# A change to a kernel

A Trainium2 kernel in Tile for eight cores. Each change is traced through the code before it is run; then its result is given, and at the end why.

## The inputs

From the reference program:

~~~python
kernel_name = 'mk_seq_postln_d2_jaxref_r8_0e98e3'
~~~

The reference program's inputs, by name, type and shape, before any split over the cores:

~~~text
L0_attn_x: bfloat16 [8, 256, 256]
L0_attn_w_qkv: bfloat16 [256, 768]
L0_attn_w_out: bfloat16 [256, 256]
L0_attn_ln_scale: bfloat16 [16]
L0_attn_ln_bias: bfloat16 [16]
L0_ffn_w_gate: bfloat16 [1024, 256]
L0_ffn_w_up: bfloat16 [1024, 256]
L0_ffn_w_down: bfloat16 [256, 1024]
L1_attn_wq: bfloat16 [256, 256]
L1_attn_wk: bfloat16 [256, 256]
L1_attn_wv: bfloat16 [256, 256]
L1_attn_wo: bfloat16 [256, 256]
L1_attn_rel_pos: bfloat16 [127, 8]
L1_ffn_router_w: bfloat16 [8, 256]
L1_ffn_w_gate: bfloat16 [8, 256, 176]
L1_ffn_w_up: bfloat16 [8, 256, 176]
L1_ffn_w_down: bfloat16 [8, 176, 256]
L1_ffn_sw_gate: bfloat16 [256, 704]
L1_ffn_sw_up: bfloat16 [256, 704]
L1_ffn_sw_down: bfloat16 [704, 256]
L1_ffn_shared_gate_w: bfloat16 [256]
~~~

## The kernel

This version passes the check below.

~~~python
from contextlib import ExitStack
import ml_dtypes
import numpy as np
import concourse.bass as bass
from concourse import mybir
from concourse.kernels.custom_comms.mesh import tile_mesh_allgather_device
_CORES = ("core_a", "core_b", "hbm")
BF = mybir.dt.bfloat16
F32 = mybir.dt.float32
ACT = mybir.ActivationFunctionType
ALU = mybir.AluOpType
AX = mybir.AxisListType
EPS = 1e-5
LIFT = 70.0
PHASE1 = """
p P 3 p P T p P 2 p P 6 p P a p P a A 3 a a a A A a A a A a A f D A A A f A T T f A A F f F f f q F q q F F F R Q 3 Q 2 Q
"""
PHASE2 = """
a a a a a a a a A a A a A a A a A a m A m A m m A m A m A m A m A m A M m M m M M m M m m M m m M M M M M M
"""
def input_shard_spec():
    return {"L0_attn_x": (_CORES, None, None)}
class _Table:
    def __init__(self):
        self.parts, self.off, self.pos = [], {}, 0
    def add(self, name, arr):
        arr = np.asarray(arr, np.float32)
        full = np.zeros((128, arr.shape[1]), np.float32)
        full[: arr.shape[0]] = arr
        self.parts.append(full)
        self.off[name] = (self.pos, arr.shape[0], arr.shape[1])
        self.pos += arr.shape[1]
    def data(self):
        return np.concatenate(self.parts, 1).astype(ml_dtypes.bfloat16)
def _tables():
    p = np.arange(128)
    d = p % 16
    early, late = _Table(), _Table()
    inv = 1.0 / 10000.0 ** (np.arange(0, 16, 2, dtype=np.float32) / 16)
    ang = np.arange(256, dtype=np.float32)[None, :] * inv[d % 8][:, None]
    early.add("cos", np.cos(ang))
    early.add("sin", np.where(d < 8, 1.0, -1.0)[:, None] * np.sin(ang))
    blk = (p[:, None] // 16 == p[None, :] // 16) / 16.0
    cen = np.eye(128) - blk
    early.add("center", cen)
    early.add("centerp", cen[np.where(d < 8, p + 8, p - 8)])
    early.add("mean", blk)
    early.add("ident", np.eye(128))
    early.add("ident2", 2 * np.eye(128))
    early.add("rep16", np.arange(16)[:, None] == d[None, :])
    early.add("mask2", np.stack([(p % 32) // 16 == v for v in range(2)], 1))
    early.add("mask4", np.stack([(p % 64) // 8 == v for v in range(4)], 1))
    early.add("sign", np.where(p % 64 < 32, 1.0, -1.0)[:, None])
    bound = np.stack([(p % 64 >= 32) & ((p % 32) // 8 == v) for v in range(4)], 1)
    early.add("bound", bound * -1.0 / np.sqrt(8.0) * (1 + 2.0**-7))
    sel = np.zeros((9, 256))
    sel[:8, :128] = np.arange(8)[:, None] == p[None, :] // 16
    sel[8, 128:] = 1
    late.add("sel", 0.5 * sel)
    src = np.clip(318 - np.arange(512), 0, 126)
    late.add("toep", np.arange(127)[:, None] == src[None, :])
    return early, late
def kernel(tc, ins, outs):
    nc = tc.nc
    pe, act, dve, pool = nc.tensor, nc.scalar, nc.vector, nc.gpsimd
    early, late = _tables()
    etab = nc.inline_tensor(early.data(), name="etab")
    ltab = nc.inline_tensor(late.data(), name="ltab")
    with ExitStack() as es:
        W = es.enter_context(tc.tile_pool(name="w", bufs=1))
        S = es.enter_context(tc.tile_pool(name="s", bufs=2))
        R2 = es.enter_context(tc.tile_pool(name="r2", bufs=3))
        R4 = es.enter_context(tc.tile_pool(name="r4", bufs=4))
        PC = es.enter_context(tc.tile_pool(name="pc", bufs=2, space=bass.MemoryType.PSUM))
        phase = es.enter_context(ExitStack())
        pools = {}
        def open_pools(**bufs):
            phase.close()
            for tag, n in bufs.items():
                pools[tag] = phase.enter_context(tc.tile_pool(name="p" + tag, bufs=n, space=bass.MemoryType.PSUM))
        def pa(name, dt=F32, n=1024):
            return pools["a"].tile([128, n], dt, name=name, tag="a")
        def pb(name, dt=F32, n=512):
            return pools["b"].tile([128, n], dt, name=name, tag="b")
        def pc_(name, dt=F32, n=512):
            return PC.tile([128, n], dt, name=name, tag="c")
        open_pools(z=1, b=5)
        pwz = pools["z"].tile([128, 512], F32, name="pwz")
        wz = W.tile([128, 512], BF, name="wz")
        dve.memset(wz[:], 0.0)
        for i in range(10):
            pe.matmul(pwz[:], lhsT=wz[:, 0:128], rhs=wz[:], start=True, stop=True)
        wqkv = W.tile([128, 2, 768], BF, name="wqkv")
        wqs = ins["L0_attn_w_qkv"].rearrange("(k p) e -> p k e", p=128)
        act.dma_start(out=wqkv[:, :, 0:512], in_=wqs[:, :, 0:512])
        xT = W.tile([128, 2, 256], BF, name="xT")
        nc.sync.dma_start_transpose(out=xT[:], in_=ins["L0_attn_x"][0, :, :])
        ct = W.tile([128, early.pos], BF, name="ct")
        nc.sync.dma_start(out=ct[:], in_=etab[:, :])
        act.dma_start(out=wqkv[:, :, 512:768], in_=wqs[:, :, 512:768])
        lnv = W.tile([16, 2], BF, name="lnv")
        act.dma_start(out=lnv[:, 0:1], in_=ins["L0_attn_ln_scale"].rearrange("(p o) -> p o", o=1))
        act.dma_start(out=lnv[:, 1:2], in_=ins["L0_attn_ln_bias"].rearrange("(p o) -> p o", o=1))
        relp = W.tile([127, 8], BF, name="relp")
        act.dma_start(out=relp[:], in_=ins["L1_attn_rel_pos"][:, :])
        lt = W.tile([128, late.pos], BF, name="lt")
        act.dma_start(out=lt[:], in_=ltab[:, :])
        act.preload_act_table_set("natural_log_exp_and_others")
        x = W.tile([128, 2, 256], BF, name="x")
        nc.sync.dma_start(out=x[:], in_=ins["L0_attn_x"].rearrange("o (t p) e -> p (o t) e", p=128))
        wout = W.tile([128, 2, 256], BF, name="wout")
        nc.sync.dma_start(out=wout[:], in_=ins["L0_attn_w_out"].rearrange("(k p) e -> p k e", p=128))
        wgT = W.tile([128, 2, 1024], BF, name="wgT")
        wuT = W.tile([128, 2, 1024], BF, name="wuT")
        wdT = W.tile([128, 8, 256], BF, name="wdT")
        waT = W.tile([128, 4, 2, 256], BF, name="waT")
        for sn, dst in (("L0_ffn_w_gate", wgT), ("L0_ffn_w_up", wuT), ("L0_ffn_w_down", wdT)):
            nc.sync.dma_start_transpose(out=dst[:], in_=ins[sn][:, :])
        for i, n in enumerate(("wq", "wk", "wv", "wo")):
            nc.sync.dma_start_transpose(out=waT[:, i, :, :], in_=ins["L1_attn_" + n][:, :])
        rsg = W.tile([9, 256], BF, name="rsg")
        nc.sync.dma_start(out=rsg[0:8, :], in_=ins["L1_ffn_router_w"][:, :])
        nc.sync.dma_start(out=rsg[8:9, :], in_=ins["L1_ffn_shared_gate_w"].rearrange("(o d) -> o d", o=1))
        wg1 = W.tile([128, 2, 2112], BF, name="wg1")
        wu1 = W.tile([128, 2, 2112], BF, name="wu1")
        for t, en, sn in ((wg1, "L1_ffn_w_gate", "L1_ffn_sw_gate"), (wu1, "L1_ffn_w_up", "L1_ffn_sw_up")):
            for k in range(2):
                nc.sync.dma_start(
                    out=t[:, k, 0:1408].rearrange("p (e i) -> p e i", e=8),
                    in_=ins[en][:, k * 128 : (k + 1) * 128, :].rearrange("e p i -> p e i"),
                )
            nc.sync.dma_start(out=t[:, :, 1408:2112], in_=ins[sn].rearrange("(k p) i -> p k i", p=128))
        wd1 = W.tile([128, 17, 256], BF, name="wd1")
        nc.sync.dma_start(
            out=wd1[:, 0:11, :],
            in_=ins["L1_ffn_w_down"].rearrange("e i h -> (e i) h").rearrange("(p c) h -> p c h", p=128),
        )
        nc.sync.dma_start(out=wd1[:, 11:16, :], in_=ins["L1_ffn_sw_down"][0:640, :].rearrange("(c p) h -> p c h", p=128))
        nc.sync.dma_start(out=wd1[0:64, 16, :], in_=ins["L1_ffn_sw_down"][640:704, :])
        def cst(name, a=0, b=None):
            tab, til = (early, ct) if name in early.off else (late, lt)
            o, rows, cols = tab.off[name]
            return til[0:rows, o + a : o + (cols if b is None else b)]
        ident = cst("ident")
        epsb = W.tile([128, 1], F32, name="epsb")
        dve.memset(epsb[:], EPS)
        lift = W.tile([128, 1], F32, name="lift")
        dve.memset(lift[:], LIFT)
        mhalf = W.tile([128, 1], F32, name="mhalf")
        dve.memset(mhalf[:], -0.5)
        va0 = W.tile([128, 2, 16, 17], BF, name="va0")
        pool.memset(va0[:], 1.0)
        va1 = W.tile([128, 2, 32, 9], BF, name="va1")
        pool.memset(va1[:], 1.0)
        one = W.tile([128, 128], F32, name="one")
        pool.memset(one[:], 1.0)
        msk = W.tile([128, 11], F32, name="msk")
        dve.tensor_copy(msk[:, 0:2], cst("mask2"))
        dve.tensor_scalar(msk[:, 2:6], cst("mask4"), float(1.0 / np.sqrt(8.0)), None, ALU.mult)
        dve.tensor_copy(msk[:, 6:10], cst("bound"))
        dve.tensor_copy(msk[:, 10:11], cst("sign"))
        def feat(src, dst, eng):
            ps = pb("ft", BF, 1024)
            for k in range(2):
                pe.transpose(ps[:, k * 128 : (k + 1) * 128], src[:, k * 128 : (k + 1) * 128], ident)
            v = ps[:, 0:256].rearrange("p (k t) -> p k t", k=2)
            if eng is act:
                act.copy(dst, v)
            else:
                eng.tensor_copy(dst, v)
        def ln_stats(src, eps=EPS):
            st = R2.tile([128, 6], F32, name="st")
            mv = R2.tile([128, 2], F32, name="mv")
            dve.bn_stats(st[:], src)
            dve.bn_aggr(mv[:], st[:])
            ve = R2.tile([128, 1], F32, name="ve")
            dve.tensor_scalar(ve[:], mv[:, 1:2], eps, None, ALU.add)
            rs = R2.tile([128, 1], F32, name="rs")
            pool.tensor_tensor(rs[:], ve[:], mhalf[:], ALU.pow)
            return mv, rs
        def ln_apply(src, stats, name):
            mv, rs = stats
            hi = S.tile([128, 256], BF, name=name)
            dve.tensor_scalar(hi[:], src, mv[:, 0:1], rs[:], ALU.subtract, ALU.mult)
            return hi
        def ln_rest(src, stats, hi, name):
            low = S.tile([128, 256], BF, name=name)
            dve.scalar_tensor_tensor(low[:], src, stats[1][:], hi[:], ALU.mult, ALU.subtract)
            return low
        def spin(n):
            for _ in range(n):
                pe.matmul(pwz[:], lhsT=wz[:, 0:128], rhs=wz[:], start=True, stop=True)
        def residual(ps, parts, lhs=None):
            for i, r in enumerate(parts):
                pe.matmul(ps, lhsT=ident if lhs is None else lhs, rhs=r, start=i == 0, stop=False, skip_group_check=True)
        x1s, x2s, x3s = {}, {}, {}
        lnc = W.tile([128, 2], F32, name="lnc")
        qn = W.tile([128, 2, 256], BF, name="qn")
        km = W.tile([128, 2, 2, 256], BF, name="km")
        def l0_project(t):
            tq = slice(t * 128, (t + 1) * 128)
            pp = pb("pp")
            for g in range(4):
                for k in range(2):
                    pe.matmul(pp[:, g * 128 : (g + 1) * 128], lhsT=wqkv[:, k, g * 128 : (g + 1) * 128], rhs=xT[:, k, tq], start=k == 0, stop=k == 1)
            ppv = pp[:].rearrange("p (g t) -> p g t", g=4)
            yield
            ra = R2.tile([128, 4, 128], BF, name="ra")
            rb = R2.tile([128, 4, 128], BF, name="rb")
            dve.tensor_tensor(ra[:], ppv, cst("cos")[:, tq].unsqueeze(1).broadcast_to([128, 4, 128]), ALU.mult)
            dve.tensor_tensor(rb[:], ppv, cst("sin")[:, tq].unsqueeze(1).broadcast_to([128, 4, 128]), ALU.mult)
            yield
            pc = pc_("pc")
            pe.matmul(pc[:], lhsT=cst("center"), rhs=ra[:].rearrange("p a b -> p (a b)"), start=True, stop=False)
            pe.matmul(pc[:], lhsT=cst("centerp"), rhs=rb[:].rearrange("p a b -> p (a b)"), start=False, stop=True)
            sq = R2.tile([128, 512], BF, name="sq")
            act.square(sq[:], pc[:])
            yield
            pvv = pb("pvv")
            pe.matmul(pvv[:], lhsT=cst("mean"), rhs=sq[:], start=True, stop=True)
            rstd = R2.tile([128, 512], F32, name="rstd")
            act.activation(rstd[:], pvv[:], ACT.Ln, bias=epsb[:])
            act.activation(rstd[:], rstd[:], ACT.Exp, scale=-0.5)
            yield
            tn = R2.tile([128, 512], F32, name="tn")
            dve.scalar_tensor_tensor(tn[:], pc[:], lnc[:, 0:1], rstd[:], ALU.mult, ALU.mult)
            act.activation(qn[:, :, tq], tn[:, 0:256].rearrange("p (a b) -> p a b", a=2), ACT.Identity, bias=lnc[:, 1:2])
            for v in range(2):
                dve.tensor_scalar(km[:, :, v, tq], tn[:, 256:512].rearrange("p (a b) -> p a b", a=2), lnc[:, 1:2], msk[:, v : v + 1], ALU.add, ALU.mult)
            yield
            pv = pb("pv")
            for k in range(2):
                pe.matmul(pv[:, 0:256], lhsT=xT[:, k, tq], rhs=wqkv[:, k, 512:768], start=k == 0, stop=k == 1)
            act.copy(va0[:, t, :, 0:16], pv[:, 0:256].rearrange("p (h d) -> p h d", d=16))
            yield
        def l0_attention(t):
            av = pc_("av")
            nk = t + 1
            hp = 4 // nk
            todo = []
            def scores(g0, X):
                tiles = [pb("sc0_%d" % i) for i in range(2)]
                heads = [[], []]
                for hh in range(hp):
                    g, v = (hh // 2, hh % 2) if t == 0 else (g0, hh)
                    for kc in range(nk):
                        for i in range(2):
                            r = 2 * X + i
                            rows = slice(32 * r, 32 * r + 32)
                            o = (hh * nk + kc) * 128
                            pe.matmul(
                                tiles[i][:, o : o + 128], lhsT=km[rows, g, v, kc * 128 : (kc + 1) * 128],
                                rhs=qn[rows, g, t * 128 : (t + 1) * 128], start=True, stop=True,
                            )
                            heads[i].append((g * 8 + 2 * r + v, kc, o))
                for i in range(2):
                    s2 = R2.tile([128, 512], F32, name="s2")
                    act.square(s2[:], tiles[i][:])
                    s4 = R4.tile([128, 512], BF, name="s4")
                    if t == 1 and i == 1 and X == 1:
                        act.square(s4[:], s2[:])
                    else:
                        dve.tensor_tensor(s4[:], s2[:], s2[:], ALU.mult)
                    s4v = s4[:].rearrange("p (n k c) -> p n k c", k=nk, c=128)[:, :, nk - 1, :]
                    pool.affine_select(s4v, s4v, [[0, 4 // nk], [1, 128]], ALU.is_ge, 0.0, base=0, channel_multiplier=-1)
                    todo.append((s4, heads[i]))
            def sums():
                for _ in range(2):
                    s4, heads = todo.pop(0)
                    for h, kc, o in sorted(heads):
                        pe.matmul(av[:, h * 17 : (h + 1) * 17], lhsT=s4[:, o : o + 128], rhs=va0[:, kc, h, :], start=kc == 0, stop=kc == nk - 1)
            pairs = [(g0, X) for g0 in range(nk) for X in range(2)]
            for i, p in enumerate(pairs):
                scores(*p)
                yield
                if t == 1 and i >= 1:
                    sums()
                    yield
            while todo:
                sums()
                yield
            avv = av[:, 0:272].rearrange("p (h d) -> p h d", d=17)
            rec = R2.tile([128, 16], F32, name="rec")
            dve.reciprocal(rec[:], avv[:, :, 16])
            at = R2.tile([128, 256], BF, name="at")
            dve.tensor_tensor(
                at[:].rearrange("p (h d) -> p h d", d=16), avv[:, :, 0:16], rec[:].unsqueeze(2).broadcast_to([128, 16, 16]), ALU.mult
            )
            yield
            atT = S.tile([128, 2, 128], BF, name="atT")
            feat(at, atT[:], act)
            po = pb("po")
            residual(po[:, 0:256], [x[:, t, :]])
            for k in range(2):
                pe.matmul(po[:, 0:256], lhsT=atT[:, k, :], rhs=wout[:, k, :], start=False, stop=k == 1, skip_group_check=True)
            yield
            st = ln_stats(po[:, 0:256])
            yield
            hi = ln_apply(po[:, 0:256], st, "x1")
            x1s[t] = hi, ln_rest(po[:, 0:256], st, hi, "x1l")
            yield
        rT = W.tile([128, 2, 9], BF, name="rT")
        def router_weights():
            prt = pb("prt", BF, 1024)
            for k in range(2):
                pe.transpose(prt[:, k * 16 : k * 16 + 9], rsg[:, k * 128 : (k + 1) * 128], ident[0:9, 0:9])
            dve.tensor_copy(rT[:], prt[:, 0:32].rearrange("p (k n) -> p k n", k=2)[:, :, 0:9])
            yield
        ebias = W.tile([128, 2, 256], BF, name="ebias")
        def bias_table():
            fcol = W.tile([127, 1], F32, name="fcol")
            dve.reduce_sum(fcol[:], relp[:], axis=AX.X)
            ff = W.tile([127, 128], F32, name="ff")
            dve.tensor_scalar(ff[:], one[0:127, :], fcol[:], 0.125, ALU.mult, ALU.mult)
            fhl = W.tile([127, 2, 128], BF, name="fhl")
            dve.tensor_copy(fhl[:, 0, :], ff[:])
            dve.tensor_tensor(fhl[:, 1, :], ff[:], fhl[:, 0, :], ALU.subtract)
            yield
            pt = pb("pt")
            for i in range(2):
                pe.matmul(pt[:], lhsT=fhl[:, i, :], rhs=cst("toep"), start=i == 0, stop=i == 1)
            yield
            nfmax = W.tile([128, 1], F32, name="nfmax")
            dve.tensor_reduce(nfmax[:], pt[:], AX.X, ALU.max, negate=True)
            skew = W.tile([128, 512], BF, name="skew")
            act.activation(skew[:], pt[:], ACT.Exp, bias=nfmax[:])
            skd = nc.dram_tensor("skew_dram", [129 * 512], BF, kind="Internal")
            nc.sync.dma_start(out=skd[0 : 128 * 512].rearrange("(p c) -> p c", c=512), in_=skew[:])
            for kc in range(2):
                st = 255 - kc * 128
                nc.sync.dma_start(
                    out=ebias[:, kc, :], in_=skd[st : st + 511 * 128].rearrange("(p c) -> p c", c=511)[:, 0:256]
                )
            yield
        def gated(weights, xt, chunks, P, out, pg, pu):
            for ps, w in ((pg, weights[0]), (pu, weights[1])):
                for i, c in enumerate(chunks):
                    for k in range(2):
                        pe.matmul(ps[0:P, i * 128 : (i + 1) * 128], lhsT=w[:, k, c], rhs=xt[:, k, :], start=k == 0, stop=k == 1)
            m = len(chunks) * 128
            th = R2.tile([128, 512], BF, name="th")
            act.activation(th[0:P, 0:m], pg[0:P, 0:m], ACT.Tanh, scale=0.5)
            w = R2.tile([128, 512], BF, name="gw")
            dve.scalar_tensor_tensor(w[0:P, 0:m], th[0:P, 0:m], 1.0, pg[0:P, 0:m], ALU.add, ALU.mult)
            dve.tensor_tensor(out, w[0:P, 0:m], pu[0:P, 0:m], ALU.mult)
        def l0_ffn(t):
            x1, x1l = x1s[t]
            x1T = S.tile([128, 2, 128], BF, name="x1T")
            feat(x1, x1T[:], dve)
            py = pc_("py")
            residual(py[:, 0:256], [x1[:], x1l[:]], cst("ident2"))
            h0 = S.tile([128, 8, 128], BF, name="h0")
            yield
            for c in range(0, 8, 4):
                pg, pu = pb("pg"), pb("pu")
                gated((wgT, wuT), x1T, [slice(i * 128, (i + 1) * 128) for i in range(c, c + 4)], 128, h0[:, c : c + 4, :].rearrange("p a b -> p (a b)"), pg, pu)
                yield
            for c in range(8):
                pe.matmul(py[:, 0:256], lhsT=h0[:, c, :], rhs=wdT[:, c, :], start=False, stop=c == 7, skip_group_check=True)
            yield
            st = ln_stats(py[:, 0:256], 4 * EPS)
            yield
            hi = ln_apply(py[:, 0:256], st, "x2")
            x2s[t] = hi, ln_rest(py[:, 0:256], st, hi, "x2l")
            yield
        qa = W.tile([128, 4, 256], BF, name="qa")
        kb = W.tile([128, 4, 256], BF, name="kb")
        km1 = W.tile([128, 4, 4, 256], BF, name="km1")
        kab = W.tile([128, 2, 4], F32, name="kab")
        kq = W.tile([128, 4], F32, name="kq")
        waD = W.tile([128, 2, 2, 512], BF, name="waD")
        def twice():
            for w in range(2):
                for k in range(2):
                    pool.tensor_copy(
                        waD[:, w, k, :].rearrange("p (a d b) -> p a d b", a=8, d=2),
                        waT[:, w, k, :].rearrange("p (a b) -> p a b", a=8).unsqueeze(2).broadcast_to([128, 8, 2, 32]),
                    )
            yield
        def l1_project(t):
            tq = slice(t * 128, (t + 1) * 128)
            x2T = S.tile([128, 2, 128], BF, name="x2T")
            feat(x2s[t][0], x2T[:], dve)
            yield
            ps = []
            for w in (1, 0):
                ps.append(pb("pkq%d" % w))
                for G in range(4):
                    for k in range(2):
                        pe.matmul(ps[-1][:, G * 128 : (G + 1) * 128], lhsT=waD[:, w, k, G * 128 : (G + 1) * 128], rhs=x2T[:, k, :], start=k == 0, stop=k == 1)
            pkv, pqv = [p[:].rearrange("p (g q) -> p g q", g=4) for p in ps]
            act.copy(kb[:, :, tq], pkv)
            dve.tensor_reduce(kab[:, t, :], pkv, AX.X, ALU.max, apply_absolute_value=True)
            qf = R2.tile([128, 4, 128], BF, name="qf")
            act.copy(qf[:], pqv)
            if t:
                dve.tensor_tensor(kab[:, 0, :], kab[:, 0, :], kab[:, 1, :], ALU.max)
                for a in (32, 96):
                    dve.tensor_copy(kq[a : a + 32, :], kab[a : a + 32, 0, :])
            else:
                dve.tensor_copy(kq[:], one[:, 0:4])
            yield
            pv1 = pb("pv1")
            for k in range(2):
                pe.matmul(pv1[:, 0:256], lhsT=x2T[:, k, :], rhs=waT[:, 2, k, :], start=k == 0, stop=k == 1)
            act.copy(va1[:, t, :, 0:8], pv1[:, 0:256].rearrange("p (h d) -> p h d", d=8))
            dve.scalar_tensor_tensor(qa[:, :, tq], qf[:], msk[:, 10:11], qf[:], ALU.mult, ALU.max)
            for j in range(4):
                dve.tensor_scalar(km1[:, j, :, tq], kb[:, :, tq], msk[:, 2 + j : 3 + j], msk[:, 6 + j : 7 + j], ALU.mult, ALU.add)
                if t and j < 2:
                    dve.tensor_scalar(qa[:, j, :], qa[:, j, :], kq[:, j : j + 1], None, ALU.mult)
            if t:
                for j in range(2, 4):
                    dve.tensor_scalar(qa[:, j, :], qa[:, j, :], kq[:, j : j + 1], None, ALU.mult)
            yield
        def l1_attention(t):
            x2, x2l = x2s[t]
            tq = slice(t * 128, (t + 1) * 128)
            av = pc_("av1")
            todo = []
            def scores(G, jp):
                ps = pa("sc1")
                heads = []
                for hh in range(2):
                    j = 2 * jp + hh
                    for kc in range(2):
                        for i in range(2):
                            rows = slice(64 * i, 64 * i + 64)
                            o = i * 512 + hh * 256
                            if kc == 0:
                                heads.append((8 * G + 4 * i + j, o))
                            pe.matmul(
                                ps[:, o + kc * 128 : o + (kc + 1) * 128], lhsT=km1[rows, j, G, kc * 128 : (kc + 1) * 128],
                                rhs=qa[rows, G, tq], start=True, stop=True,
                            )
                e = R4.tile([128, 1024], BF, name="e")
                act.activation(e[:], ps[:], ACT.Exp, bias=lift[:])
                ev = e[:].rearrange("p (n k q) -> p n k q", n=4, k=2)
                dve.tensor_tensor(ev, ev, ebias[:, :, tq].unsqueeze(1).broadcast_to([128, 4, 2, 128]), ALU.mult)
                todo.append((e, heads))
            def sums():
                e, heads = todo.pop(0)
                for h, o in heads:
                    for kc in range(2):
                        pe.matmul(
                            av[:, h * 9 : (h + 1) * 9], lhsT=e[:, o + kc * 128 : o + (kc + 1) * 128], rhs=va1[:, kc, h, :],
                            start=kc == 0, stop=kc == 1,
                        )
            for i in range(8):
                scores(i // 2, i % 2)
                if i > 1:
                    sums()
                yield
            sums()
            sums()
            yield
            avv = av[:, 0:288].rearrange("p (h d) -> p h d", d=9)
            rec = R2.tile([128, 32], F32, name="rec1")
            dve.tensor_scalar(rec[:], avv[:, :, 8], 1e-30, None, ALU.max)
            dve.reciprocal(rec[:], rec[:])
            at = R2.tile([128, 256], BF, name="at1")
            dve.tensor_tensor(
                at[:].rearrange("p (h d) -> p h d", d=8), avv[:, :, 0:8], rec[:].unsqueeze(2).broadcast_to([128, 32, 8]), ALU.mult
            )
            yield
            atT = S.tile([128, 2, 128], BF, name="at1T")
            feat(at, atT[:], dve)
            po = pb("po1")
            residual(po[:, 0:256], [x2[:], x2l[:]])
            for k in range(2):
                pe.matmul(po[:, 0:256], lhsT=atT[:, k, :], rhs=waT[:, 3, k, :], start=False, stop=k == 1, skip_group_check=True)
            yield
            st = ln_stats(po[:, 0:256])
            yield
            hi = ln_apply(po[:, 0:256], st, "x3")
            x3s[t] = hi, ln_rest(po[:, 0:256], st, hi, "x3l")
            yield
        def moe(t, wide):
            x3, x3l = x3s[t]
            x3T = S.tile([128, 2, 128], BF, name="x3T")
            feat(x3, x3T[:], dve)
            yield
            plg = pb("plg")
            for k in range(2):
                pe.matmul(plg[:, 0:9], lhsT=x3T[:, k, :], rhs=rT[:, k, :], start=k == 0, stop=k == 1)
            lg = R2.tile([128, 9], F32, name="lg")
            dve.tensor_copy(lg[:], plg[:, 0:9])
            mx = R2.tile([128, 8], F32, name="mx")
            dve.max(mx[:], lg[:, 0:8])
            nm = R2.tile([128, 1], F32, name="nm")
            dve.tensor_scalar(nm[:], mx[:, 0:1], -1.0, None, ALU.mult)
            ee = R2.tile([128, 9], F32, name="ee")
            act.activation(ee[:, 8:9], lg[:, 8:9], ACT.Tanh, scale=0.5)
            act.activation(ee[:, 0:8], lg[:, 0:8], ACT.Exp, bias=nm[:])
            yield
            me = R2.tile([128, 8], F32, name="me")
            dd = R2.tile([128, 1], F32, name="dd")
            cb = R2.tile([128, 9], BF, name="cb")
            dve.tensor_scalar(cb[:, 8:9], ee[:, 8:9], 0.5, 0.5, ALU.mult, ALU.add)
            dve.scalar_tensor_tensor(me[:], lg[:, 0:8], mx[:, 1:2], ee[:, 0:8], ALU.is_ge, ALU.mult, accum_out=dd[:])
            rd = R2.tile([128, 1], F32, name="rd")
            dve.reciprocal(rd[:], dd[:])
            dve.tensor_scalar(cb[:, 0:8], me[:], rd[:], None, ALU.mult)
            yield
            pct = pb("pct", BF, 1024)
            pe.transpose(pct[0:9, 0:128], cb[:], ident)
            combT = R2.tile([9, 128], BF, name="combT")
            dve.tensor_copy(combT[:], pct[0:9, 0:128])
            yield
            pcb = pb("pcb")
            for s in range(2):
                pe.matmul(pcb[:, s * 128 : (s + 1) * 128], lhsT=cst("sel", s * 128, (s + 1) * 128), rhs=combT[:], start=True, stop=True)
            cB = S.tile([128, 2, 128], BF, name="cB")
            act.copy(cB[:].rearrange("p a b -> p (a b)"), pcb[:, 0:256])
            yield
            pz = pc_("pz")
            residual(pz[:, 0:256], [x3[:], x3l[:]])
            hp = S.tile([128, 17, 128], BF, name="hp")
            h1 = S.tile([128, 17, 128], BF, name="h1")
            n = 4 if wide else 2
            late = []
            def scale(c0, m, P):
                for a, b, s in ((c0, min(c0 + m, 11), 0), (max(c0, 11), c0 + m, 1)):
                    if b > a:
                        eng = pool if t == 0 or c0 == 4 else dve
                        eng.tensor_tensor(
                            h1[0:P, a:b, :], hp[0:P, a:b, :], cB[0:P, s, :].unsqueeze(1).broadcast_to([P, b - a, 128]), ALU.mult
                        )
            def down(c0, m, P):
                for c in range(c0, c0 + m):
                    pe.matmul(pz[:, 0:256], lhsT=h1[0:P, c, :], rhs=wd1[0:P, c, :], start=False, stop=c == 16, skip_group_check=True)
            for c0 in range(0, 17, n):
                m = min(n, 16 - c0) if c0 < 16 else 1
                P = 128 if c0 < 16 else 64
                cols = [slice(c, 1408, 11) if c < 11 else slice(1408 + (c - 11) * 128, 1408 + (c - 11) * 128 + P) for c in range(c0, c0 + m)]
                if wide:
                    pg = pa("pg")
                    pg, pu = pg[:, 0:512], pg[:, 512:1024]
                else:
                    pg = pb("pgb")
                    pg, pu = pg[:, 0:256], pg[:, 256:512]
                gated((wg1, wu1), x3T, cols, P, hp[0:P, c0 : c0 + m, :].rearrange("p a b -> p (a b)"), pg, pu)
                scale(c0, m, P)
                if len(late) > (0 if wide else 1):
                    down(*late.pop(0))
                late.append((c0, m, P))
                yield
            while late:
                down(*late.pop(0))
            yield
            x4 = ln_apply(pz[:, 0:256], ln_stats(pz[:, 0:256]), "x4")
            every = W.tile([128, 8, 256], BF, name="every%d" % t)
            tile_mesh_allgather_device(tc, every[:], x4[:], "R p f -> S p R f", replica_groups=[list(range(8))])
            nc.sync.dma_start(out=outs[0].rearrange("r (t p) e -> p r t e", p=128)[:, :, t, :], in_=every[:])
            yield
        def run(make, text):
            live = {}
            for c in text.split():
                if c.isdigit():
                    spin(int(c))
                    continue
                if c not in live:
                    live[c] = make[c]()
                assert next(live[c], "end") != "end", c
            for c, g in live.items():
                assert next(g, "end") == "end", c
        ET = mybir.EngineType
        with tc.manual_schedule(engines={ET.PE, ET.Activation, ET.DVE, ET.Pool}):
            pln = pb("pln")
            pe.matmul(pln[:, 0:2], lhsT=cst("rep16"), rhs=lnv[:, :], start=True, stop=True)
            dve.tensor_copy(lnc[:], pln[:, 0:2])
            run(
                {
                    "p": lambda: l0_project(0), "P": lambda: l0_project(1), "a": lambda: l0_attention(0), "A": lambda: l0_attention(1),
                    "f": lambda: l0_ffn(0), "F": lambda: l0_ffn(1), "q": lambda: l1_project(0), "Q": lambda: l1_project(1),
                    "T": bias_table, "R": router_weights, "D": twice,
                },
                PHASE1,
            )
            open_pools(a=2, b=2)
            run(
                {
                    "a": lambda: l1_attention(0), "A": lambda: l1_attention(1), "m": lambda: moe(0, False), "M": lambda: moe(1, True),
                },
                PHASE2,
            )
~~~

## The check

Each version is built for the chip and then run in the instruction-level simulator with its race detector on. The run must end, and the outputs must be finite and agree with the reference within bounds. A version can fail by a data race, a semaphore race, a deadlock, NaN or inf, wrong values, a read of memory that it has not written, or a refusal by the build. The simulator fills memory that was never written with NaN and refuses most reads of bytes that still belong to an earlier tile. Tile gives a tile its slot at its first write; tiles of one tag take their slots in the order in which the code first writes them, while other ready work may be reordered; a deadlock over slots is found when the kernel is built. The race detector takes semaphore waits and drains, with what follows from them, as order. Queue order serves between TensorE's matmuls and transposes, except in the row-tile case below; on another engine it does not order a compute instruction's write after an earlier compute instruction's read, whatever the distance. It also counts as data races, when nothing orders them, two engines on one PSUM bank and 32-partition quadrant, reads included; two matmuls from different row tiles of one tiling mode into one bank and quadrant; and two Pool instructions in which different Q7 cores both read or both write the same 16 partitions, the cores being counted from each operand's start partition. A wait on an engine's compute instruction covers its earlier compute instructions. Most reads of SBUF or PSUM bytes last written under another tensor's name are refused, padding included.

## Change 1, to the kernel above

~~~diff
--- before.py
+++ after.py
@@ -13,7 +13,7 @@
 EPS = 1e-5
 LIFT = 70.0
 PHASE1 = """
-p P 3 p P T p P 2 p P 6 p P a p P a A 3 a a a A A a A a A a A f D A A A f A T T f A A F f F f f q F q q F F F R Q 3 Q 2 Q
+p P p P p P p P p P p P a a a A a a A A a A a A a A f D A A A T T T A f f A A F f f f q F F F q q F F R Q Q Q
 """
 PHASE2 = """
 a a a a a a a a A a A a A a A a A a m A m A m m A m A m A m A m A m A M m M m M M m M m m M m m M M M M M M
@@ -233,6 +233,7 @@
                 pe.matmul(pv[:, 0:256], lhsT=xT[:, k, tq], rhs=wqkv[:, k, 512:768], start=k == 0, stop=k == 1)
             act.copy(va0[:, t, :, 0:16], pv[:, 0:256].rearrange("p (h d) -> p h d", d=16))
             yield
+        masks = [None]
         def l0_attention(t):
             av = pc_("av")
             nk = t + 1
@@ -262,7 +263,7 @@
                     else:
                         dve.tensor_tensor(s4[:], s2[:], s2[:], ALU.mult)
                     s4v = s4[:].rearrange("p (n k c) -> p n k c", k=nk, c=128)[:, :, nk - 1, :]
-                    pool.affine_select(s4v, s4v, [[0, 4 // nk], [1, 128]], ALU.is_ge, 0.0, base=0, channel_multiplier=-1)
+                    masks[0] = pool.affine_select(s4v, s4v, [[0, 4 // nk], [1, 128]], ALU.is_ge, 0.0, base=0, channel_multiplier=-1)
                     todo.append((s4, heads[i]))
             def sums():
                 for _ in range(2):
@@ -372,10 +373,11 @@
         def twice():
             for w in range(2):
                 for k in range(2):
-                    pool.tensor_copy(
-                        waD[:, w, k, :].rearrange("p (a d b) -> p a d b", a=8, d=2),
-                        waT[:, w, k, :].rearrange("p (a b) -> p a b", a=8).unsqueeze(2).broadcast_to([128, 8, 2, 32]),
-                    )
+                    with tc.issue_after(masks[0].ins):
+                        pool.tensor_copy(
+                            waD[:, w, k, :].rearrange("p (a d b) -> p a d b", a=8, d=2),
+                            waT[:, w, k, :].rearrange("p (a b) -> p a b", a=8).unsqueeze(2).broadcast_to([128, 8, 2, 32]),
+                        )
             yield
         def l1_project(t):
             tq = slice(t * 128, (t + 1) * 128)
@@ -565,22 +567,21 @@
             for c, g in live.items():
                 assert next(g, "end") == "end", c
         ET = mybir.EngineType
-        with tc.manual_schedule(engines={ET.PE, ET.Activation, ET.DVE, ET.Pool}):
-            pln = pb("pln")
-            pe.matmul(pln[:, 0:2], lhsT=cst("rep16"), rhs=lnv[:, :], start=True, stop=True)
-            dve.tensor_copy(lnc[:], pln[:, 0:2])
-            run(
-                {
-                    "p": lambda: l0_project(0), "P": lambda: l0_project(1), "a": lambda: l0_attention(0), "A": lambda: l0_attention(1),
-                    "f": lambda: l0_ffn(0), "F": lambda: l0_ffn(1), "q": lambda: l1_project(0), "Q": lambda: l1_project(1),
-                    "T": bias_table, "R": router_weights, "D": twice,
-                },
-                PHASE1,
-            )
-            open_pools(a=2, b=2)
-            run(
-                {
-                    "a": lambda: l1_attention(0), "A": lambda: l1_attention(1), "m": lambda: moe(0, False), "M": lambda: moe(1, True),
-                },
-                PHASE2,
-            )
+        pln = pb("pln")
+        pe.matmul(pln[:, 0:2], lhsT=cst("rep16"), rhs=lnv[:, :], start=True, stop=True)
+        dve.tensor_copy(lnc[:], pln[:, 0:2])
+        run(
+            {
+                "p": lambda: l0_project(0), "P": lambda: l0_project(1), "a": lambda: l0_attention(0), "A": lambda: l0_attention(1),
+                "f": lambda: l0_ffn(0), "F": lambda: l0_ffn(1), "q": lambda: l1_project(0), "Q": lambda: l1_project(1),
+                "T": bias_table, "R": router_weights, "D": twice,
+            },
+            PHASE1,
+        )
+        open_pools(a=2, b=2)
+        run(
+            {
+                "a": lambda: l1_attention(0), "A": lambda: l1_attention(1), "m": lambda: moe(0, False), "M": lambda: moe(1, True),
+            },
+            PHASE2,
+        )
~~~

### Trace

1. Hunks in order.
 - `PHASE1`: new interleaving, and the digits (calls to `spin`, matmuls into `pwz`) are gone. Touches PSUM tags `b` (5 slots) and `c` (2), R2 (3), R4 `s4` (4), S (2).
 - `masks = [None]`, and `masks[0] = pool.affine_select(...)`: keeps the last mask instruction; operands unchanged.
 - `twice`: each of four Pool copies into `waD` is traced inside `tc.issue_after(masks[0].ins)`.
 - The tail: `tc.manual_schedule(...)` around both `run` calls is removed, so the four engines are ordered by the scheduler. Same calls, dedented.

2. Does each generator still end exactly? `run` asserts `next(live[c], "end") != "end"`, then "end" afterwards.
 - `l0_project` has 6 yields: 6 `p`, 6 `P`.
 - `l0_attention(0)`: `nk`=1, 2 scores + 2 sums + 4 = 8. The `a` count is 3+2+1+1+1 = 8.
 - `l0_attention(1)`: 4 scores, 3 sums inside the loop, 1 left over, 4 tail = 12. The `A` count is 1+2+1+1+1+3+1+2 = 12.
 - `l0_ffn`: 1+2+1+1+1 = 6; `f` is 1+2+3, `F` is 1+3+2.
 - `l1_project`: 3; `q` 1+2, `Q` 3. `T` 3, `R` 1, `D` 1.

 All asserts hold.

3. Are Python values set before use? `x1s[0]` is set in a8, and `f` first comes after a8 and A6. `x1s[1]` is set at A12, just before F1. `x2s[0]` is set at f6, then q1; `x2s[1]` at F6, then R and Q1. `masks[0]` at `D` holds the mask of A6 (the fourth `scores`), not None. `D` precedes q2, the first reader of `waD`. `ebias` is traced at T3, before phase 2.

4. R4 tag `s4`, 4 slots, two tiles per `scores`. By hand: a1 2, a2 4, a3 (`sums`) 2, A1 4, a4 2, a5, A2 4, A3 2, a6, A4 4, a7, A5 2, a8, A6 4, f1, D, A7 2, A8 0. The count touches 4 and never asks for a fifth.

5. PSUM `c`, 2 slots. `pc` of p and P: written at p3 and P3, last read at p5 and P5, so two. `av` of a: first written at a3, last read at a5. `av` of A: first written at A3, after a5, and read to A9. `py` of f: from f1 (after A6), so `av`+`py` = 2. F1 comes after A12, so the two `py` = 2 until f6. Never three.

6. PSUM `b`, 5 slots. `pp` is held across one yield for p and P: 2. `sc0_0` and `sc0_1` are read in the same step. `po` is held from a6 to a8 while A4 and A5 run; A4's score pair makes 3. `po` of A is held from A10 to A12 with `pg` and `pu` at f2, f3: 3. `pt` lives T2 to T3, which are adjacent. `pkq1` and `pkq0` are consumed in-step. Below 5.

7. R2 and S. `ra`, `rb`, `sq`, `rstd` have at most two live; `mv`, `rs` are held from the stats step to the apply step, at most two; `x1`, `x2`, `x2T`, `h0` have one per t. They fit 3 and 2.

8. Can the free scheduler deadlock over slots? Take the earliest unscheduled instruction in code order. Its producers are scheduled; later tiles of its tag cannot have taken its slot, since first writes go in code order; steps 4 to 7 show that code order always leaves a slot. So it can go. Phase 2's text is unchanged and was issued in code order on the four engines with these slots, so code order is feasible there too. The new edges from `twice` point backwards. No cycle.

9. Does the removal lose waits? Semaphores come from tracked accesses; the fixed order only chose positions. Tests on the parts that share bytes: `kq` is written by `dve.tensor_copy(kq[:], one[:, 0:4])`, later overwritten on rows 32 and 96, and read as a scalar, all through one tile name. `qa[:, j, :]` in place follows both column writes by overlap. `skd` is written and read by sync DMAs of the same named tensor. These are ordinary dependencies.

10. Sharper question: `av` packs many accumulation groups in one bank. For t=1, `affine_select` touches only the `nk - 1` chunk, so the kc=0 matmuls of a `sums` could be ready before the kc=1 ones. If h1 kc=0 (`start=kc == 0`) passed ahead of h0 kc=1, it would clear h0's bits: the Trainium skill's PSUM page says a first-flag matmul clears the whole bank on its quadrants, and the earlier group then overwrites silently. Only an order between disjoint columns prevents this. The bank tracker covers same-bank pairs within a tensor, two TensorE instructions getting queue order; that keeps h0 kc=0, h0 kc=1, h1 kc=0 in code order. The same closes `pp`, `pkq`, `av1`, and the `py`/`pz` sums opened by `residual` with `start=i == 0`.

11. Row tiles. In `scores`, `tiles[i]` takes only rows 32r for one r, so each bank sees one row tile; a reused slot waits for the `act.square` that waited on the matmuls. In `l1_attention`, `i * 512` floats puts each 64-row half in its own bank. The skill's collision rule is met under any order.

12. The `issue_after` edge is NoSync. Do `waD` copies share bytes with the masks? No: `waT`/`waD` against `s4`. Pool operands start at partition 0 in both, so the Q7 cores own the same partitions. The copies still wait for the `waT` DMA transposes by data.

13. Remaining: `pwz` is written by its ten early matmuls and never read, so losing `spin` loses no value. Banks are 1+5+2 and then 4+2+2 = 8. Transposes are all on `nc.sync`, one stream. The all-gather helper's body is not printed; its operands are unchanged.

14. Weighing: counts, slots, names and waits close. The riskiest new access is the freely scheduled `pe.matmul(av[:, h * 17 : ...], start=kc == 0, ...)`, closed by same-bank queue order on the one tile `av`. The forecast is a pass, with residual doubt on that order and on the unseen helper.

Verdict before the run: it passes the check (chance of passing: 82 in 100).

### Result

The version passed the check.

## Why change 1 passed

A near version read memory that it had not written, or went out of bounds:

~~~text
concourse.bass_interp.WorkerFailure: Worker process crashed during simulation: 1 (exit code 1), 2 (exit code 1), 3 (exit code 1), 4 (exit code 1), 5 (exit code 1), 6 (exit code 1), 7 (exit code 1), 8 (exit code 1)
Worker 1 raised RuntimeError: Attempt to read data for sbuf tensor waD_200 (id: 40) accessed memory that's uninitialized
(The other workers' errors are in this exception's `raised`, and on stderr.)
~~~

From that version to this one:

~~~diff
--- before.py
+++ after.py
@@ -14,5 +14,5 @@
 LIFT = 70.0
 PHASE1 = """
-p P p P p P p P p P p P a a a A a a A A a A a A a A f A A A T T T A f f A A F f f f q F F F q q F F R Q Q Q D
+p P p P p P p P p P p P a a a A a a A A a A a A a A f D A A A T T T A f f A A F f f f q F F F q q F F R Q Q Q
 """
 PHASE2 = """
@@ -234,4 +234,5 @@
             act.copy(va0[:, t, :, 0:16], pv[:, 0:256].rearrange("p (h d) -> p h d", d=16))
             yield
+        masks = [None]
         def l0_attention(t):
             av = pc_("av")
@@ -263,5 +264,5 @@
                         dve.tensor_tensor(s4[:], s2[:], s2[:], ALU.mult)
                     s4v = s4[:].rearrange("p (n k c) -> p n k c", k=nk, c=128)[:, :, nk - 1, :]
-                    pool.affine_select(s4v, s4v, [[0, 4 // nk], [1, 128]], ALU.is_ge, 0.0, base=0, channel_multiplier=-1)
+                    masks[0] = pool.affine_select(s4v, s4v, [[0, 4 // nk], [1, 128]], ALU.is_ge, 0.0, base=0, channel_multiplier=-1)
                     todo.append((s4, heads[i]))
             def sums():
@@ -373,8 +374,9 @@
             for w in range(2):
                 for k in range(2):
-                    pool.tensor_copy(
-                        waD[:, w, k, :].rearrange("p (a d b) -> p a d b", a=8, d=2),
-                        waT[:, w, k, :].rearrange("p (a b) -> p a b", a=8).unsqueeze(2).broadcast_to([128, 8, 2, 32]),
-                    )
+                    with tc.issue_after(masks[0].ins):
+                        pool.tensor_copy(
+                            waD[:, w, k, :].rearrange("p (a d b) -> p a d b", a=8, d=2),
+                            waT[:, w, k, :].rearrange("p (a b) -> p a b", a=8).unsqueeze(2).broadcast_to([128, 8, 2, 32]),
+                        )
             yield
         def l1_project(t):
~~~

The place most easily broken is the order in which `waD` is traced. `twice` is its only writer. Its first reader is the matmul `lhsT=waD[:, w, k, G * 128 : (G + 1) * 128]` in `l1_project`, which runs at the second `q`. The line that keeps this right is the `PHASE1` text `A f D A A A ... q F F F q q F F R Q Q Q`: `D` comes before every `q`. Tile builds read-after-write dependencies from the tile's access history as instructions are traced, so those matmuls wait for the copies.

The near version had the same stream with `D` last, after `R Q Q Q`. All `l1_project` matmuls were traced while `waD` had no writer. No dependency on a write existed, and the copies could only be ordered after those reads. The message names `waD_200` as read while uninitialized, which ties it to that line.

`issue_after` is a NoSync edge. It places the four copies behind the sixth `A` step's mask on Pool, and would not repair a late `D`. In the passing kernel `D` also stood before the first `q`.

With the fixed schedule gone, same-bank order in `av` rests on Tile's bank dependencies: two TensorE instructions get queue order.

On a chip. No chip run of this version is shown, and a pass in the simulator leaves that open.

The trace in hindsight. The forecast was right. Step 3 decided it: "`D` precedes `q2`, the first reader of `waD`", which is exactly what the near version broke. Recounted against the code, the 8 `a` and 12 `A` steps, the `s4` peak of 4, two `c` slots and 8 banks in each phase hold. The run settles the doubt in step 10 for the simulator, where the order of the groups in `av` rested on Tile's documented queue order, and the slot argument of step 8 for this text. Step 13 rested on the unprinted body of the all-gather helper, whose call is unchanged.

To carry over. When a change moves a generator step that writes a tile in a text-driven trace order, check that the step still stands before the first step that reads the tile. An issue-order edge added beside it does not replace that.
